# Pacing of the GPSIMD background DMAs (table zero-fill and expert weight loads) through the attention phase

A Trainium2 kernel in raw Bass, reviewed for correctness before it was run.

## The reference

~~~python
import numpy as np
import jax
import jax.numpy as jnp
def _softmax(x, axis=-1):
    return jax.nn.softmax(x, axis=axis)
def _gelu(x):
    return jax.nn.gelu(x, approximate=True)
def _silu(x):
    return jax.nn.silu(x)
def _sigmoid(x):
    return jax.nn.sigmoid(x)
def _layernorm(x, axis=-1, eps=1e-05):
    m = jnp.mean(x, axis=axis, keepdims=True)
    v = jnp.var(x, axis=axis, keepdims=True)
    return (x - m) / jnp.sqrt(v + eps)
def _scatter_add(tgt, idx, src, axis=0):
    return tgt.at[idx].add(src)
def _segment_sum(src, seg, n):
    return jax.ops.segment_sum(src, seg, n)
kernel_name = 'mk_sandwich_d1_jaxref_r4_2a57c9'
def setup_inputs(seed: int=0):
    np.random.seed(seed)
    _w = jnp.asarray
    def _L0_attn_setup():
        import math
        import jax, jax.numpy as jnp
        import numpy as np
        NUM_HEAD = 16
        BLOCK_SIZE = 512
        def get_slopes(n):
            def pow2(n):
                start = 2 ** (-2 ** (-(math.log2(n) - 3)))
                return [start * start ** i for i in range(n)]
            if math.log2(n).is_integer():
                return pow2(n)
            c = 2 ** math.floor(math.log2(n))
            return pow2(c) + get_slopes(2 * c)[0::2][:n - c]
        key = jax.random.key(seed)
        ks = jax.random.split(key, 5)
        B, T, C = (4, 512, 256)
        x = jax.random.normal(ks[0], (B, T, C), dtype=jnp.float32)
        Wq = 0.02 * jax.random.normal(ks[1], (C, C), dtype=jnp.float32)
        Wk = 0.02 * jax.random.normal(ks[2], (C, C), dtype=jnp.float32)
        Wv = 0.02 * jax.random.normal(ks[3], (C, C), dtype=jnp.float32)
        Wo = 0.02 * jax.random.normal(ks[4], (C, C), dtype=jnp.float32)
        return {'x': x, 'Wq': Wq, 'Wk': Wk, 'Wv': Wv, 'Wo': Wo}
    _L0_attn_in = _L0_attn_setup()
    def _L0_ffn_setup():
        import jax, jax.numpy as jnp
        import numpy as np
        B, S, H, I, E, TOP_K = (1, 512, 256, 512, 8, 2)
        key = jax.random.key(seed)
        ks = jax.random.split(key, 6)
        x = jax.random.normal(ks[0], (B, S, H), dtype=jnp.float32)
        Wr = jax.random.normal(ks[1], (H, E), dtype=jnp.float32) * (1.0 / np.sqrt(H))
        br = jnp.zeros((E,), dtype=jnp.float32)
        W1 = jax.random.normal(ks[2], (E, H, I), dtype=jnp.float32) * (1.0 / np.sqrt(H))
        W3 = jax.random.normal(ks[3], (E, H, I), dtype=jnp.float32) * (1.0 / np.sqrt(H))
        W2 = jax.random.normal(ks[4], (E, I, H), dtype=jnp.float32) * (1.0 / np.sqrt(I))
        return {'x': x, 'Wr': Wr, 'br': br, 'W1': W1, 'W3': W3, 'W2': W2}
    _L0_ffn_in = _L0_ffn_setup()
    _d = {'L0_attn_x': _L0_attn_in['x'], 'L0_attn_Wq': _L0_attn_in['Wq'], 'L0_attn_Wk': _L0_attn_in['Wk'], 'L0_attn_Wv': _L0_attn_in['Wv'], 'L0_attn_Wo': _L0_attn_in['Wo'], 'L0_ffn_Wr': _L0_ffn_in['Wr'], 'L0_ffn_br': _L0_ffn_in['br'], 'L0_ffn_W1': _L0_ffn_in['W1'], 'L0_ffn_W3': _L0_ffn_in['W3'], 'L0_ffn_W2': _L0_ffn_in['W2']}
    _x0 = _d['L0_attn_x']
    _d['L0_attn_x'] = jax.random.normal(jax.random.fold_in(jax.random.key(seed), 1), (1, 4096, 256), dtype=_x0.dtype)
    del _x0
    return _d
def reference(L0_attn_x, L0_attn_Wq, L0_attn_Wk, L0_attn_Wv, L0_attn_Wo, L0_ffn_Wr, L0_ffn_br, L0_ffn_W1, L0_ffn_W3, L0_ffn_W2):
    def _L0_attn_ref(x, Wq, Wk, Wv, Wo):
        import math
        import jax, jax.numpy as jnp
        import numpy as np
        NUM_HEAD = 16
        BLOCK_SIZE = 512
        def get_slopes(n):
            def pow2(n):
                start = 2 ** (-2 ** (-(math.log2(n) - 3)))
                return [start * start ** i for i in range(n)]
            if math.log2(n).is_integer():
                return pow2(n)
            c = 2 ** math.floor(math.log2(n))
            return pow2(c) + get_slopes(2 * c)[0::2][:n - c]
        B, T, C = x.shape
        nh, hd = (NUM_HEAD, C // NUM_HEAD)
        q = (x @ Wq).reshape(B, T, nh, hd).transpose(0, 2, 1, 3)
        k = (x @ Wk).reshape(B, T, nh, hd).transpose(0, 2, 1, 3)
        v = (x @ Wv).reshape(B, T, nh, hd).transpose(0, 2, 1, 3)
        attn = jnp.einsum('bhqd,bhkd->bhqk', q, k) / jnp.sqrt(jnp.float32(hd))
        slopes = jnp.asarray(get_slopes(nh), dtype=jnp.float32)
        bias = slopes[:, None] * (jnp.arange(T, dtype=jnp.float32) - (BLOCK_SIZE - 1))
        attn = attn + bias[None, :, None, :]
        causal = jnp.tril(jnp.ones((T, T), dtype=bool))
        masked = jnp.where(causal[None, None], attn.astype(jnp.float32), jnp.finfo(jnp.float32).min)
        probs = jax.nn.softmax(masked, axis=-1)
        out = jnp.einsum('bhqk,bhkd->bhqd', probs, v)
        out = out.transpose(0, 2, 1, 3).reshape(B, T, C)
        return out @ Wo
    def _L0_ffn_ref(x, Wr, br, W1, W3, W2):
        import jax, jax.numpy as jnp
        import numpy as np
        B, S, H, I, E, TOP_K = (1, 512, 256, 512, 8, 2)
        logits = jnp.einsum('bsh,he->bse', x, Wr) + br
        routing_weights, expert_indices = jax.lax.top_k(logits, TOP_K)
        routing_weights = jax.nn.softmax(routing_weights, axis=-1)
        c = jnp.sum(jax.nn.one_hot(expert_indices, E, dtype=x.dtype) * routing_weights[..., None], axis=-2)
        gate = jnp.einsum('bsh,ehi->besi', x, W1)
        up = jnp.einsum('bsh,ehi->besi', x, W3)
        h = jax.nn.silu(gate) * up
        y = jnp.einsum('besi,eih->besh', h, W2)
        out = jnp.einsum('bse,besh->bsh', c, y)
        return out
    x = L0_attn_x
    x = x + _layernorm(_L0_attn_ref(_layernorm(x, axis=-1), L0_attn_Wq, L0_attn_Wk, L0_attn_Wv, L0_attn_Wo), axis=-1)
    x = x + _layernorm(_L0_ffn_ref(_layernorm(x, axis=-1), L0_ffn_Wr, L0_ffn_br, L0_ffn_W1, L0_ffn_W3, L0_ffn_W2), axis=-1)
    return x
_drawn_inputs = setup_inputs
def setup_inputs(seed=0):
    import zlib
    import numpy as np
    out = dict(_drawn_inputs(seed))
    spreads = {'L0_ffn_br': (0.0, 0.1)}
    factors = {}
    for name, (base, spread) in spreads.items():
        noise = np.random.default_rng([zlib.crc32(name.encode()), seed]).standard_normal(out[name].shape)
        drawn = base * np.exp(spread * noise) if base else spread * noise
        out[name] = jnp.asarray(drawn.astype(out[name].dtype))
    for name, factor in factors.items():
        out[name] = (out[name] * factor).astype(out[name].dtype)
    return out
~~~

## The kernel before

This version passed the check below.

Parts that the change does not touch are left out, as marked.

~~~python
from contextlib import ExitStack
import concourse.bass as bass
from concourse import mybir
ALU = mybir.AluOpType
ACT = mybir.ActivationFunctionType
AX = mybir.AxisListType
F32 = mybir.dt.float32
BF16 = mybir.dt.bfloat16
I32 = mybir.dt.int32
U32 = mybir.dt.uint32
P = 128
T, C = 4096, 256
NH, HD = 16, 16
E, FF, TOPK = 8, 512, 2
KC = C // P
CH = 512
NCH = T // CH
TPC = CH // P
NT = T // P
G, HPG = 4, 4
EPS = 1e-5
ONE = 1
SCALE = HD ** -0.5
Q_PARTS = (1, 1, 2, 0, 0, 0)
K_PARTS = (0, 1, 0, 0, 1, 2)
PROD = len(Q_PARTS) * HD
MAXROW = PROD
ROWS = PROD + 6
PART_ROWS = 3 * HD
ROUTE_TILES = (TOPK * T + E * (P - 1)) // P
TILES = ROUTE_TILES + ROUTE_TILES % 2
TABLE_ROWS = (E - 1) * T + TILES * P
# ... lines 33 to 36 left out
def host_constants():
# ... lines 38 to 44 left out
    k_rows = np.ones((G, 6, HPG, T), bf16)
    for n, part in enumerate((high, mid, low)):
        k_rows[:, 3 + n] = part.reshape(G, HPG, T)
    q_rows = np.zeros((6, HPG, CH), bf16)
    q_rows[3:] = 1
    future = np.triu(np.ones((P, P), f32), 1) * f32(-1e30)
# ... lines 51 to 54 left out
class Kit:
    def __init__(self, nc, ctx):
        self.nc, self.ctx = nc, ctx
    def sb(self, name, shape, dt=F32):
        return self.ctx.enter_context(self.nc.sbuf_tensor(name, shape, dt))
    def ps(self, name, shape, dt=F32):
        return self.ctx.enter_context(self.nc.psum_tensor(name, shape, dt))
    def sem(self, name):
        return self.ctx.enter_context(self.nc.semaphore(name))
def start_at_one(eng, semaphores):
    for semaphore in semaphores:
        eng.sem_inc(semaphore, ONE)
def pass_wait(eng, passed):
    eng.sem_inc(passed, 1)
def project_phase(nc, x, wq, wk, wv, eye, q_parts, k_parts, v_aug):
    with ExitStack() as ctx:
# ... lines 71 to 87 left out
        v_ps = kit.ps("p_v_ps", [P, 2, 2, C])
        weights_in = kit.sem("p_weights_in")
        weights_ordered = kit.sem("p_weights_ordered")
        x_in = [kit.sem(f"p_x_in{s}") for s in range(2)]
# ... lines 92 to 108 left out
        STORES = 4 * 2
        LN_STEPS = 3 + 2 * 4
        @block.gpsimd
        def _(pool):
            start_at_one(pool, from_one)
            pool.dma_start(ident[:], eye).then_inc(weights_in, 16)
            for w, src in zip((*w_raw, w_sb[2]), (wq, wk, wv)):
                pool.dma_start(w[:], src.rearrange("(k p) n -> p k n", p=P)).then_inc(weights_in, 16)
            for s in range(2):
                pool.memset(v_st[s][:, :, :, HD:HD + 1], 1.0)
                last = pool.memset(v_st[s][:, :, :, HD + 1:32], 0.0)
            last.then_inc(v_ones, 1)
            pool.wait_ge(weights_in, 64)
            for w, raw in zip(w_sb, w_raw):
                for k in range(KC):
# ... lines 124 to 127 left out
        def _(sp):
# ... lines 129 to 131 left out
            with sp.Fori(0, NCH // 2) as it:
                for s in range(2):
# ... lines 134 to 139 left out
                    for t in range(4):
                        sp.wait_ge(split_done, n * 4 + (t + 1) + ONE)
                        pass_wait(sp, passed)
                        store = (q_parts, k_parts)[t // 2]
                        for gg in range(2):
                            dst = store[2 * (t % 2) + gg, 0:PART_ROWS, :, bass.ds(n * CH, CH)].rearrange(
                                "(part d) h t -> (d h) part t", d=HD)
                            sp.dma_start(dst, parts[s][64 * gg:64 * gg + 64, t, :, :]).then_inc(
                                qk_stored[s], 16)
                    sp.wait_ge(v_ready, n * 2 + 2 + ONE)
                    pass_wait(sp, passed)
                    sp.dma_start(v_aug[bass.ds(n * CH, CH), :].rearrange("(j p) f -> p j f", p=P),
                                 v_st[s][:].rearrange("p j h e -> p j (h e)")).then_inc(v_stored[s], 16)
            for s in range(2):
                sp.wait_ge(qk_stored[s], 16 * STORES * NCH // 2 + ONE)
                sp.wait_ge(v_stored[s], 16 * NCH // 2 + ONE)
                sp.wait_ge(x_in[s], 16 * (NCH // 2 + 1))
        @block.vector
        def _(dve):
            with dve.Fori(0, NCH // 2) as it:
                for s in range(2):
# ... lines 161 to 175 left out
                    dve.wait_ge(ln, base + 3)
                    dve.wait_ge(transposed, n + ONE)
                    for j in range(TPC):
                        last = nc.vector.tensor_scalar(xn[:, j, :], x_sb[s][:, j, :], mv[:, j, 0:1],
                                                       rstd[:, j:j + 1], ALU.subtract, ALU.mult)
                    last.then_inc(xn_ready, 1)
                    for t in range(4):
# ... lines 183 to 189 left out
                        nc.vector.tensor_tensor(parts[s][:, t, 2, :], rest[:], parts[s][:, t, 1, :],
                                                ALU.subtract).then_inc(split_done, 1)
                        dve.wait_ge(split_done, n * 4 + (t + 1) + ONE)
        @block.scalar
        def _(act):
            act.wait_ge(v_ones, 1)
            with act.Fori(0, NCH // 2) as it:
                for s in range(2):
                    n = it * 2 + s
                    act.wait_ge(var_ready, n + 1)
                    nc.scalar.activation(std[:], var_eps[:], ACT.Sqrt).then_inc(std_ready, 1)
                    act.wait_ge(transposed, n + 1 + ONE)
                    act.wait_ge(v_done, n * 2 + ONE)
                    for k in range(KC):
                        last = nc.scalar.activation(xnT[:, k, :], xT_ps[:, k, :], ACT.Copy)
                    last.then_inc(xT_ready, 1)
                    act.wait_ge(qk_stored[s], it * (16 * STORES) + ONE)
                    for t in range(4):
                        act.wait_ge(qk_done, n * 4 + (t + 1))
                        nc.scalar.activation(parts[s][:, t, 0, :], qk_ps[:, t, :], ACT.Copy,
                                             scale=SCALE if t < 2 else 1.0).then_inc(high_ready, 1)
                    act.wait_ge(v_stored[s], it * 16 + ONE)
                    for u in range(2):
                        act.wait_ge(v_done, n * 2 + (u + 1) + ONE)
                        nc.scalar.activation(v_st[s][:, 2 * u:2 * u + 2, :, 0:HD],
                                             v_ps[:, u, :, :].rearrange("p j (h d) -> p j h d", h=NH),
                                             ACT.Copy).then_inc(v_ready, 1)
        @block.tensor
        def _(pe):
            pe.wait_ge(weights_in, 64)
            pe.wait_ge(weights_ordered, 1)
            with pe.Fori(0, NCH) as n:
                pe.wait_ge(xn_ready, n + 1)
                pe.wait_ge(xT_ready, n + ONE)
                for k in range(KC):
                    for j in range(TPC):
                        last = nc.tensor.transpose(xT_ps[:, k, j * P:(j + 1) * P],
                                                   xn[:, j, k * P:(k + 1) * P], ident[:])
                last.then_inc(transposed, 1)
                pe.wait_ge(xT_ready, n + 1 + ONE)
                pe.wait_ge(split_done, n * 4 + ONE)
                for t in range(4):
                    w, m = w_sb[t // 2], t % 2
                    for k in range(KC):
                        last = nc.tensor.matmul(qk_ps[:, t, :], w[:, k, m * P:(m + 1) * P], xnT[:, k, :],
                                                start=(k == 0), stop=(k == KC - 1))
                    last.then_inc(qk_done, 1)
                pe.wait_ge(v_ready, n * 2 + ONE)
                for j in range(TPC):
                    for k in range(KC):
                        last = nc.tensor.matmul(v_ps[:, j // 2, j % 2, :], xnT[:, k, j * P:(j + 1) * P],
                                                w_sb[2][:, k, :], start=(k == 0), stop=(k == KC - 1))
                    if j % 2:
                        last.then_inc(v_done, 1)
def chunk_steps(c):
    return TPC * (c + 1)
STEPS = sum(chunk_steps(c) for c in range(NCH))
UNITS = STEPS * HPG
STEP0 = [sum(chunk_steps(d) for d in range(c)) for c in range(NCH + 1)]
LEAD = 3
TURN_GAP = 4
Q_RELOAD = 16
RELOAD = 10
TAIL = 8
def max_units(c):
    return [(kc, j, hp) for kc in range(c + 1) for j in range(TPC) for hp in range(2)]
def max_unit0(c):
    return c // NCH * MAX_UNITS + sum(len(max_units(d)) for d in range(c % NCH))
MAX_UNITS = sum(len(max_units(c)) for c in range(NCH))
def turn_behind(c):
    return 0 if c % NCH == NCH - 1 else 4
def max_events(c):
    events = [("unit", c, i) for i in range(len(max_units(c % NCH)))]
    if c > 0:
        events.insert(turn_behind(c - 1), ("turn", c - 1))
    return events
def group_plan():
    deadlines = [(STEP0[c] * HPG - TAIL, max_unit0(c + 1)) for c in range(LEAD, NCH)]
    at, done = Q_RELOAD, max_unit0(LEAD)
    after = {}
    place = {}
    while deadlines:
        knot = max(deadlines, key=lambda d: (d[1] - done) / (d[0] - at))
        for m in range(done, knot[1]):
            place[m] = at + (m - done) * (knot[0] - at) // (knot[1] - done)
        deadlines = [d for d in deadlines if d[0] > knot[0]]
        at, done = knot
    at = (STEP0[NCH - 1] + TPC) * HPG + RELOAD
    for m in range(done, max_unit0(NCH + LEAD)):
        place[m] = at + (m - done) * (UNITS - TAIL - at) // (max_unit0(NCH + LEAD) - done)
    u = 0
    for c in range(LEAD, NCH + LEAD):
        for what in max_events(c):
            if what[0] == "unit":
                u = max(u, place[max_unit0(c) + what[2]])
            elif turn_behind(what[1]) == 0:
                u += TURN_GAP
            if c >= NCH and what[0] == "unit":
                u = max(u, (STEP0[NCH - 1] + TPC * (c - NCH + 1)) * HPG + RELOAD)
            u = min(u, UNITS - 1)
            after.setdefault(u, []).append(what)
    return after
def attention_phase(nc, q_parts, k_parts, v_aug, q_rows, k_rows, masks, o_dram, table, weight_loads, weights_in):
    with ExitStack() as ctx:
        kit = Kit(nc, ctx)
        SLOTS_Q, SLOTS_ST, SLOTS_P = LEAD + 1, 3, 3
        assert NCH % SLOTS_Q == 0
        PLAN = group_plan()
        IN_ORDER = [w for c in range(NCH + LEAD) for w in max_events(c)]
        EVENTS = MAX_UNITS + NCH
        assert EVENTS % 2 == 0 and STEPS % SLOTS_P == 0 and UNITS % SLOTS_ST == 0
        k_sb = kit.sb("a_k", [P, HPG, T], BF16)
        v_sb = kit.sb("a_v", [P, NT, HPG * 32])
        q_sb = [kit.sb(f"a_q{s}", [P, HPG, CH], BF16) for s in range(SLOTS_Q)]
        probs = [kit.sb(f"a_p{s}", [P, HPG, CH]) for s in range(SLOTS_P)]
        o_sb = [kit.sb(f"a_o{s}", [P, CH]) for s in range(2)]
        ZEROS = 2048
        zeros = kit.sb("a_zeros", [P, ZEROS])
        ident = kit.sb("a_ident", [P, P], BF16)
        mask_q = kit.sb("a_mask_q", [P, P], BF16)
        mask_k = kit.sb("a_mask_k", [P, P], BF16)
        part_max = kit.sb("a_part_max", [P, TPC * HPG, NCH])
        neg_max = kit.sb("a_neg_max", [P, TPC, HPG])
        max_rest = kit.sb("a_max_rest", [P, TPC, HPG])
        max_cols = kit.sb("a_max_cols", [P, TPC, HPG, 32], BF16)
        st_ps = kit.ps("a_st_ps", [P, SLOTS_ST, CH])
        mx_ps = [kit.ps(f"a_mx_ps{s}", [P, 2, CH]) for s in range(2)]
        ot_ps = kit.ps("a_ot_ps", [P, CH])
        consts_in = kit.sem("a_consts_in")
        cols_zero = kit.sem("a_cols_zero")
        zeros_ready = kit.sem("a_zeros_ready")
        table_zeroed = kit.sem("a_table_zeroed")
        q_in = [kit.sem(f"a_q_in{s}") for s in range(SLOTS_Q)]
        k_in = [kit.sem(f"a_k_in{n}") for n in range(NCH)]
        v_in = [kit.sem(f"a_v_in{n}") for n in range(NCH)]
        scores_ready = kit.sem("a_scores_ready")
        probs_ready = kit.sem("a_probs_ready")
        pv_done = kit.sem("a_pv_done")
        o_copied = kit.sem("a_o_copied")
        o_stored = [kit.sem(f"a_o_stored{s}") for s in range(2)]
        max_ready = kit.sem("a_max_ready")
        max_reduced = kit.sem("a_max_reduced")
        max_step = kit.sem("a_max_step")
        cols_ready = kit.sem("a_cols_ready")
        turned = kit.sem("a_turned")
        rows_written = kit.sem("a_rows_written")
        passed = kit.sem("a_passed")
        from_one = (scores_ready, *o_stored, o_copied)
        block = ctx.enter_context(nc.Block())
        Q_LOAD, K_LOAD = 7 * 16, 4 * 16
        MAX_STEPS = 4
        EVENT = {what: n for n, what in enumerate(IN_ORDER)}
        def load_q(eng, g, c):
            dst, tok = q_sb[c % SLOTS_Q], slice(c * CH, (c + 1) * CH)
            done = q_in[c % SLOTS_Q]
            for r, part in enumerate(Q_PARTS):
                eng.dma_start(dst[r * HD:(r + 1) * HD, :, :],
                              q_parts[g, part * HD:(part + 1) * HD, :, tok]).then_inc(done, 16)
            eng.dma_start(dst[PROD:ROWS, :, :], q_rows).then_inc(done, 16)
        def load_k(eng, g, n):
            tok = slice(n * CH, (n + 1) * CH)
            for r0, r1 in ((0, 2 * HD), (2 * HD, PART_ROWS), (PART_ROWS, PROD)):
                eng.dma_start(k_sb[r0:r1, :, tok], k_parts[g, 0:r1 - r0, :, tok]).then_inc(k_in[n], 16)
            eng.dma_start(k_sb[PROD:ROWS, :, tok], k_rows[g, :, :, tok]).then_inc(k_in[n], 16)
            eng.dma_start(v_sb[:, n * TPC:(n + 1) * TPC, :],
                          v_aug[tok, :].rearrange("(b p) (g f) -> g p b f", p=P, g=G)[g]).then_inc(v_in[n], 16)
        @block.gpsimd
        def _(pool):
            start_at_one(pool, from_one)
            pool.dma_start(ident[:], masks[0]).then_inc(consts_in, 16)
            pool.dma_start(mask_q[:], masks[1]).then_inc(consts_in, 16)
            pool.dma_start(mask_k[:], masks[2]).then_inc(consts_in, 16)
            pool.memset(max_cols[:], 0.0).then_inc(cols_zero, 1)
            pool.memset(zeros[:], 0.0).then_inc(zeros_ready, 1)
            pool.wait_ge(zeros_ready, 1)
            flat = table.rearrange("(p r) c -> p (r c)", p=P)
            for f in range(0, flat.shape[1], ZEROS):
                pool.dma_start(flat[:, f:f + ZEROS], zeros[:]).then_inc(table_zeroed, 16)
            for dst, src in weight_loads:
                pool.dma_start(dst, src).then_inc(weights_in, 16)
            pool.wait_ge(table_zeroed, 16 * (flat.shape[1] // ZEROS))
        @block.sync
        def _(sp):
            def store_o(g, c):
                sp.wait_ge(o_copied, g * NCH + (c + 1) + ONE)
                pass_wait(sp, passed)
                sp.dma_start(o_dram[g, :, c * CH:(c + 1) * CH], o_sb[c % 2][:]).then_inc(o_stored[c % 2], 16)
            for c in range(LEAD):
                load_q(sp, 0, c)
                load_k(sp, 0, c)
            for n in range(LEAD, NCH):
                load_k(sp, 0, n)
            with sp.Fori(0, G) as g:
                nxt = (g + 1) % G
                for c in range(NCH):
                    sp.wait_ge(scores_ready, g * UNITS + STEP0[c] * HPG + ONE)
                    pass_wait(sp, passed)
                    load_q(sp, g if c + LEAD < NCH else nxt, (c + LEAD) % NCH)
                    if c > 0:
                        store_o(g, c - 1)
                for n in range(NCH):
                    last_step = STEP0[NCH - 1] + TPC * (n + 1)
                    sp.wait_ge(scores_ready, g * UNITS + last_step * HPG + ONE)
                    pass_wait(sp, passed)
                    sp.wait_ge(pv_done, g * STEPS + last_step)
                    pass_wait(sp, passed)
                    load_k(sp, nxt, n)
                store_o(g, NCH - 1)
            for s in range(2):
                sp.wait_ge(o_stored[s], 16 * G * NCH // 2 + ONE)
            for s in range(SLOTS_Q):
                sp.wait_ge(q_in[s], Q_LOAD * (G * NCH // SLOTS_Q + (1 if s < LEAD else 0)))
            for n in range(NCH):
                sp.wait_ge(k_in[n], K_LOAD * (G + 1))
                sp.wait_ge(v_in[n], 16 * (G + 1))
        @block.tensor
        def _(pe):
            pe.wait_ge(consts_in, 48)
            def wait_slot(g, n):
                if n < 2:
                    return
                what, c, *i = IN_ORDER[n - 2]
                if what == "unit":
                    pe.wait_ge(max_reduced, g * MAX_UNITS + (max_unit0(c) + i[0] + 1))
                else:
                    pe.wait_ge(rows_written, (g * NCH + (c + 1)) * HPG)
            def max_unit(slot, c, kc, j, hp):
                diagonal = kc == c % NCH
                width = (j + 1) * P if diagonal else CH
                for hh in range(2):
                    h = 2 * hp + hh
                    last = nc.tensor.matmul(mx_ps[slot][:, hh, 0:width], q_sb[c % SLOTS_Q][0:ROWS, h, j * P:(j + 1) * P],
                                            k_sb[0:ROWS, h, kc * CH:kc * CH + width], start=True, stop=not diagonal)
                    if diagonal:
                        last = nc.tensor.matmul(mx_ps[slot][:, hh, width - P:width], ident[:], mask_q[:],
                                                start=False, stop=True)
                last.then_inc(max_ready, 1)
            def turn(slot):
                for j in range(TPC):
                    last = nc.tensor.matmul(mx_ps[slot][:, 0, j * P:(j + 1) * P],
                                            max_cols[:, j, :, :].rearrange("p h e -> p (h e)"), ident[:],
                                            start=True, stop=True)
                last.then_inc(turned, 1)
            def max_event(g, what, c, i=None):
                n = EVENT[(what, c) if i is None else (what, c, i)]
                if what == "unit":
                    kc, j, hp = max_units(c % NCH)[i]
                    if i == 0:
                        pe.wait_ge(q_in[c % SLOTS_Q], (g * (NCH // SLOTS_Q) + (c // SLOTS_Q + 1)) * Q_LOAD)
                    if kc == c % NCH and j == 0 and hp == 0:
                        pe.wait_ge(k_in[kc], (g + (c // NCH + 1)) * K_LOAD)
                    wait_slot(g, n)
                    max_unit(n % 2, c, kc, j, hp)
                else:
                    wait_slot(g, n)
                    pe.wait_ge(cols_ready, g * NCH + (c + 1))
                    turn(n % 2)
            for c in range(LEAD):
                for what in max_events(c):
                    max_event(0, *what)
            with pe.Fori(0, G) as g:
                def pv(c, b):
                    n = TPC * c
                    q0 = max(0, b - n) * P
                    s = STEP0[c] + b
                    if b == 0:
                        pe.wait_ge(o_copied, g * NCH + c + ONE)
                    if b >= n and c == b // TPC and b % TPC == 0:
                        pe.wait_ge(v_in[c], (g + 1) * 16)
                    pe.wait_ge(probs_ready, g * UNITS + (s + 1) * HPG)
                    for h in range(HPG):
                        last = nc.tensor.matmul(ot_ps[32 * h:32 * h + 32, q0:CH], v_sb[:, b, 32 * h:32 * h + 32],
                                                probs[s % SLOTS_P][:, h, q0:CH], start=(b == 0),
                                                stop=(b == n + TPC - 1))
                    last.then_inc(pv_done, 1)
                pending = None
                for c in range(NCH):
                    pe.wait_ge(rows_written, (g * NCH + (c + 1)) * HPG)
                    for i in range(HPG * chunk_steps(c)):
                        b, h = divmod(i, HPG)
                        u = STEP0[c] * HPG + i
                        j = b - TPC * c
                        q0 = max(0, j) * P
                        if u >= SLOTS_ST:
                            pe.wait_ge(probs_ready, g * UNITS + (u - SLOTS_ST + 1))
                        last = nc.tensor.matmul(st_ps[:, u % SLOTS_ST, q0:CH], k_sb[0:ROWS, h, b * P:(b + 1) * P],
                                                q_sb[c % SLOTS_Q][0:ROWS, h, q0:CH], start=True, stop=(j < 0))
                        if j >= 0:
                            last = nc.tensor.matmul(st_ps[:, u % SLOTS_ST, q0:q0 + P], ident[:], mask_k[:],
                                                    start=False, stop=True)
                        last.then_inc(scores_ready, 1)
                        if h == 2 and pending is not None:
                            pv(*pending)
                        if h == 3:
                            pending = (c, b)
                        for what in PLAN.get(u, ()):
                            max_event(g, *what)
                pv(*pending)
        @block.scalar
        def _(act):
            def write_rows(g, c):
                slot = EVENT["turn", c] % 2
                act.wait_ge(turned, g * NCH + (c + 1))
                for h in range(HPG):
                    nc.scalar.activation(q_sb[c % SLOTS_Q][MAXROW:MAXROW + 3, h, :],
                                         mx_ps[slot][32 * h:32 * h + 3, 0, :], ACT.Copy).then_inc(rows_written, 1)
            for c in range(LEAD - 1):
                write_rows(0, c)
            with act.Fori(0, G) as g:
                def copy_out(c):
                    act.wait_ge(pv_done, g * STEPS + (STEP0[c] + chunk_steps(c)))
                    act.wait_ge(o_stored[c % 2], (g * (NCH // 2) + c // 2) * 16 + ONE)
                    nc.scalar.activation(o_sb[c % 2][:], ot_ps[:], ACT.Copy).then_inc(o_copied, 1)
                for c in range(NCH):
                    for i in range(HPG * chunk_steps(c)):
                        b, h = divmod(i, HPG)
                        s = STEP0[c] + b
                        q0 = max(0, b - TPC * c) * P
                        act.wait_ge(scores_ready, g * UNITS + (s * HPG + h + 1) + ONE)
                        if h == 0 and s >= SLOTS_P:
                            act.wait_ge(pv_done, g * STEPS + (s - SLOTS_P + 1))
                        nc.scalar.activation(probs[s % SLOTS_P][:, h, q0:CH], st_ps[:, (s * HPG + h) % SLOTS_ST, q0:CH],
                                             ACT.Exp).then_inc(probs_ready, 1)
                        if c > 0 and i == 4:
                            copy_out(c - 1)
                        for what, chunk, *_ in PLAN.get(s * HPG + h, ()):
# ... lines 516 to 519 left out
        def _(dve):
            def reduce_units(g, c):
                for i, (kc, j, hp) in enumerate(max_units(c % NCH)):
                    width = (j + 1) * P if kc == c % NCH else CH
                    dve.wait_ge(max_ready, g * MAX_UNITS + (max_unit0(c) + i + 1))
# ... lines 525 to 559 left out
def combine_phase(nc, x, wo, wr, br, eye, tri, tile_starts, o_dram, x1, xs_dram, place, weight, tile_expert, tile_row):
    with ExitStack() as ctx:
# ... lines 562 to 609 left out
        pos_ps = kit.ps("c_pos_ps", [P, TPC + 1, E])
        weights_in = kit.sem("c_weights_in")
        o_in = [kit.sem(f"c_o_in{s}") for s in range(2)]
        x_in = [kit.sem(f"c_x_in{n}") for n in range(NCH)]
# ... lines 614 to 634 left out
        LAST = NCH + 2
        TR_USES = [(kind, m, jj) for n in range(LAST) for kind, m in (("x2", n - 2), ("o", n)) if 0 <= m < NCH
                   for jj in range(2)]
        TR_USE = {use: number for number, use in enumerate(TR_USES)}
        @block.sync
        def _(sp):
# ... lines 641 to 643 left out
            def load_x(n):
                sp.dma_start(x1[:, n * TPC:(n + 1) * TPC, :], x[n * CH:(n + 1) * CH, :].rearrange(
                    "(j p) c -> p j c", p=P)).then_inc(x_in[n], 16)
            sp.dma_start(ident[:], eye).then_inc(weights_in, 16)
            load_o(0)
            sp.dma_start(wo_sb[:], wo.rearrange("(k p) n -> p k n", p=P)).then_inc(weights_in, 16)
            sp.dma_start(wr_sb[:], wr.rearrange("(k p) n -> p k n", p=P)).then_inc(weights_in, 16)
            load_o(1)
            sp.dma_start(br_sb[:], br.partition_broadcast(P)).then_inc(weights_in, 16)
            sp.dma_start(tri_sb[:], tri).then_inc(weights_in, 16)
            sp.dma_start(starts_sb[:], tile_starts.partition_broadcast(P)).then_inc(weights_in, 16)
            load_x(0)
            load_x(1)
# ... lines 657 to 675 left out
        def _(pe):
# ... lines 677 to 685 left out
            def turn_pair(kind, m, jj):
# ... lines 687 to 693 left out
                for j in (2 * jj, 2 * jj + 1):
                    src = xn2[:, m * TPC + j, :] if kind == "x2" else o_norm[:, j, :]
                    for k in range(KC):
                        last = nc.tensor.transpose(tr_ps[jj][:, j % 2, k * P:(k + 1) * P], src[:, k * P:(k + 1) * P],
                                                   ident[:])
                last.then_inc(tr_turned, 1)
            def multiply(kind, m, dst, srcT, w, done):
                for jj in range(2):
                    pe.wait_ge(tr_copied, TR_USE[kind, m, jj] + 1)
                    for j in (2 * jj, 2 * jj + 1):
                        for k in range(KC):
                            last = nc.tensor.matmul(dst[:, j, :], srcT[:, j, k * P:(k + 1) * P], w[:, k, :],
                                                    start=(k == 0), stop=(k == KC - 1))
                last.then_inc(done, 1)
            def count(m):
                pe.wait_ge(both_ready, m + 1)
                if m >= 1:
                    pe.wait_ge(pos_ready, m)
                flat = both[:].rearrange("p j e -> p (j e)")
                out = pos_ps[:].rearrange("p j e -> p (j e)")
                nc.tensor.matmul(out, tri_sb[:], flat, start=True, stop=False)
                for back in range(1, TPC + 1):
                    last = nc.tensor.matmul(out[:, back * E:], ones[:], flat[:, 0:(TPC + 1 - back) * E], start=False,
                                            stop=(back == TPC))
                last.then_inc(counted, 1)
            pe.wait_ge(weights_in, 6 * 16)
            pe.wait_ge(ones_ready, 1)
            turn_o(0, 0)
# ... lines 722 to 747 left out
        def _(act):
            def copy_pair(kind, m, jj):
                if m >= 1 and jj == 0:
                    act.wait_ge(logits_done if kind == "x2" else att_done, m)
                act.wait_ge(tr_turned, TR_USE[kind, m, jj] + 1)
                dst = x2T if kind == "x2" else o_nT
                nc.scalar.activation(dst[:, 2 * jj:2 * jj + 2, :], tr_ps[jj][:], ACT.Copy).then_inc(tr_copied, 1)
            for n in range(LAST):
                if n >= 2:
# ... lines 757 to 768 left out
        def _(dve):
            st = Steps(dve, step, 0)
            def divide(n):
                if n >= 1:
                    dve.wait_ge(tr_turned, TR_USE["o", n - 1, 1] + 1)
                for j in range(TPC):
                    dve.wait_ge(o_turned, n * TPC + (j + 1))
                    st.link(nc.vector.reciprocal(recip[:, j, :], o_ps[j % 2][:, :, HD]))
                    nc.vector.tensor_tensor(o_norm[:, j, :].rearrange("p (h d) -> p h d", h=NH),
                                            o_ps[j % 2][:, :, 0:HD],
                                            recip[:, j, :].unsqueeze(2).broadcast_to([P, NH, HD]),
                                            ALU.mult).then_inc(o_divided, 1)
            def variance(src, k):
                for j in range(TPC):
                    last = nc.vector.bn_stats(stats[:, j, :], src[:, j, :])
                st.link(last)
                for j in range(TPC):
                    last = nc.vector.bn_aggr(mv[:, j, :], stats[:, j, :])
                st.link(last)
                nc.vector.tensor_scalar_add(var_eps[k][:], mv[:, :, 1], EPS).then_inc(ln_var, 1)
            def norm(dst, src, k, n):
                dve.wait_ge(ln_std, 2 * n + k + 1)
                st.link(nc.vector.reciprocal(rstd[:], std[k][:]))
                for j in range(TPC):
                    last = nc.vector.tensor_scalar(dst[:, j, :], src[:, j, :], mv[:, j, 0:1], rstd[:, j:j + 1],
                                                   ALU.subtract, ALU.mult)
                return last
# ... lines 796 to 814 left out
            def locate(m):
# ... lines 816 to 825 left out
                nc.vector.tensor_copy(x_place[:, :, here], x_place_f[:, :, here]).then_inc(places_ready, 1)
            dve.wait_ge(weights_in, 6 * 16)
            dve.wait_ge(ones_ready, 1)
            for n in range(LAST):
# ... lines 830 to 869 left out
            wide = [P, TOPK * NT, E - 1]
            flat = x_place_f[:].rearrange("p k t -> p (k t)")
            st.link(nc.vector.tensor_tensor(behind[:], regions[:, 1:E].unsqueeze(1).broadcast_to(wide),
                                            flat.unsqueeze(2).broadcast_to(wide), ALU.is_le))
            st.link(nc.vector.tensor_tensor(behind[:], behind[:], skip[:, 0:E - 1].unsqueeze(1).broadcast_to(wide),
                                            ALU.mult))
            st.link(nc.vector.tensor_reduce(place_f[:], behind[:], AX.X, ALU.add))
            nc.vector.tensor_tensor(place[:].rearrange("p k t -> p (k t)"), flat, place_f[:], ALU.subtract)
            dve.wait_ge(exp_ready, 1)
            st.link(nc.vector.tensor_scalar_add(denom[:], ex[:], 1.0))
            st.link(nc.vector.reciprocal(weight[:, 0, :], denom[:]))
            nc.vector.tensor_tensor(weight[:, 1, :], ex[:], weight[:, 0, :], ALU.mult)
def experts_phase(nc, eye, w1_sb, w3_sb, w2_sb, weights_in, weights_count, tile_expert, tile_row, xs_dram, ys_dram):
    with ExitStack() as ctx:
        kit = Kit(nc, ctx)
        FC = FF // P
# ... lines 886 to 914 left out
        def _(sp):
# ... lines 916 to 940 left out
            for s in range(2):
                sp.wait_ge(y_stored[s], 16 * TILES // 2 + ONE)
        @block.gpsimd
        def _(pool):
            start_at_one(pool, from_one)
        @block.tensor
        def _(pe):
            pe.wait_ge(ident_in, 16)
            pe.wait_ge(weights_in, weights_count)
            def turn_x(n, s):
                pe.wait_ge(x_in[s], (n + (2 - s)) * 8)
# ... lines 952 to 1027 left out
        def _(dve):
# ... lines 1029 to 1038 left out
            def copy_y(n, s):
                dve.wait_ge(y_done, n + 1)
                dve.wait_ge(y_stored[s], (n - s) * 8 + ONE)
                nc.vector.tensor_copy(ys[s][:], y_ps[:]).then_inc(y_copied, 1)
            copy_xT(0, 0, False)
# ... lines 1044 to 1060 left out
def gather_phase(nc, x1, place, weight, ys_dram, out):
    with ExitStack() as ctx:
        kit = Kit(nc, ctx)
        SLOTS = 4
# ... lines 1065 to 1081 left out
        ROWS_IN = TPC * TOPK * 16
        STEPS_HERE = 5
# ... lines 1084 to 1141 left out
def block_program(nc, x, wq, wk, wv, wo, wr, br, w1, w3, w2, eye, tri, tile_starts, q_rows, k_rows, masks, out):
    x = x.rearrange("b t c -> (b t) c")
    out = out.rearrange("b t c -> (b t) c")
    q_parts = nc.dram_tensor("q_parts", [G, PART_ROWS, HPG, T], BF16).ap()
    k_parts = nc.dram_tensor("k_parts", [G, PART_ROWS, HPG, T], BF16).ap()
    v_aug = nc.dram_tensor("v_aug", [T, NH * 32], F32).ap()
    o_dram = nc.dram_tensor("o_heads", [G, P, T], F32).ap()
    xs_dram = nc.dram_tensor("table_x", [TABLE_ROWS, C], F32).ap()
    ys_dram = nc.dram_tensor("table_y", [TILES * P, C], F32).ap()
    project_phase(nc, x, wq, wk, wv, eye, q_parts, k_parts, v_aug)
    with ExitStack() as ctx:
# ... lines 1153 to 1155 left out
        w2_sb = kit.sb("w2", [P, FF // P, E * C])
        weights_in = kit.sem("expert_weights_in")
        loads = [(w1_sb[:, :, e * FF:(e + 1) * FF], w1[e].rearrange("(k p) f -> p k f", p=P)) for e in range(E)]
        loads += [(w3_sb[:, :, e * FF:(e + 1) * FF], w3[e].rearrange("(k p) f -> p k f", p=P)) for e in range(E)]
        loads += [(w2_sb[:, :, e * C:(e + 1) * C], w2[e].rearrange("(k p) c -> p k c", p=P)) for e in range(E)]
        attention_phase(nc, q_parts, k_parts, v_aug, q_rows, k_rows, masks, o_dram, xs_dram, loads, weights_in)
        x1 = kit.sb("x1", [P, NT, C])
        place = kit.sb("place", [P, TOPK, NT], U32)
# ... lines 1164 to 1166 left out
        combine_phase(nc, x, wo, wr, br, eye, tri, tile_starts, o_dram, x1, xs_dram, place, weight, tile_expert, tile_row)
        experts_phase(nc, eye, w1_sb, w3_sb, w2_sb, weights_in, 16 * len(loads), tile_expert, tile_row, xs_dram, ys_dram)
        gather_phase(nc, x1, place, weight, ys_dram, out)
INPUTS = ("L0_attn_x", "L0_attn_Wq", "L0_attn_Wk", "L0_attn_Wv", "L0_attn_Wo", "L0_ffn_Wr", "L0_ffn_br",
          "L0_ffn_W1", "L0_ffn_W3", "L0_ffn_W2")
CONSTANTS = ("eye", "tri", "tile_starts", "q_rows", "k_rows", "masks")
def kernel(**inputs):
# ... lines 1174 to 1179 left out
    for name in INPUTS + CONSTANTS:
        a = np.ascontiguousarray(inputs[name] if name in inputs else constants[name])
        arrays[name] = a
        args.append(nc.dram_tensor(name, a.shape, mybir.dt.from_np(a.dtype), kind="ExternalInput").ap())
    out = nc.dram_tensor("out", (1, T, C), F32, kind="ExternalOutput").ap()
# ... lines 1185 to 1188 left out
~~~

## The change

The attention phase also zeroes the routing table in DRAM and preloads the expert weights from the GPSIMD queue. Instead of issuing all of these DMAs at the start, the code now puts them in one list and spreads them evenly over the first three of the four head groups. Each DMA waits until the tensor engine has produced a proportional share of score units on `scores_ready`. This leaves DMA bandwidth for the first query, key and value loads, and the background traffic still finishes before the phase ends.

~~~diff
--- before.py
+++ after.py
@@ -362,13 +362,14 @@
             pool.memset(max_cols[:], 0.0).then_inc(cols_zero, 1)
             pool.memset(zeros[:], 0.0).then_inc(zeros_ready, 1)
             pool.wait_ge(zeros_ready, 1)
             flat = table.rearrange("(p r) c -> p (r c)", p=P)
-            for f in range(0, flat.shape[1], ZEROS):
-                pool.dma_start(flat[:, f:f + ZEROS], zeros[:]).then_inc(table_zeroed, 16)
-            for dst, src in weight_loads:
-                pool.dma_start(dst, src).then_inc(weights_in, 16)
-            pool.wait_ge(table_zeroed, 16 * (flat.shape[1] // ZEROS))
+            fills = [(flat[:, f:f + ZEROS], zeros[:], table_zeroed) for f in range(0, flat.shape[1], ZEROS)]
+            background = fills + [(dst, src, weights_in) for dst, src in weight_loads]
+            for n, (dst, src, done) in enumerate(background):
+                pool.wait_ge(scores_ready, (n + 1) * (G - 1) * UNITS // len(background) + ONE)
+                pool.dma_start(dst, src).then_inc(done, 16)
+            pool.wait_ge(table_zeroed, 16 * len(fills))
         @block.sync
         def _(sp):
             def store_o(g, c):
                 sp.wait_ge(o_copied, g * NCH + (c + 1) + ONE)
~~~

## The check

The check is the build for the chip, then a run in the instruction-level simulator with its race detector on. The run must end, and the outputs must be finite and agree with the reference within bounds. The ways it can end:

A. it passes
B. a data race: two accesses to the same memory (SBUF, PSUM or DRAM) that nothing orders, a PSUM bank conflict among them
C. a semaphore race: a wait that different increments can meet, or an increment or clear that is not ordered with a wait and can change what the wait sees
D. deadlock or hang: instructions wait on each other for ever, whether the build finds the cycle, the simulator stops, or the run times out
E. NaN or inf turns up in an output or on the way
F. wrong values: finite, but they differ from the reference by more than the check allows
G. a read of memory that was never written or still holds another tile's data, or an access out of bounds
H. the build refuses the kernel: no space, an operand or instruction that the hardware rules do not allow, or a check of the builder such as low-precision accumulation
I. the chip stops the program with an error

## The review, before the run

Only the GPSIMD block of `attention_phase` changes. The risks are the new waits on `scores_ready`, the counts behind `table_zeroed` and `weights_in`, and any consumer that needed the DMAs earlier.

**Wait targets.** `STEPS` is 4·(1+…+8) = 144 and `UNITS` is 576, so `(G - 1) * UNITS` is 1728. `TILES` is 72 and `TABLE_ROWS` is 28672 + 9216 = 37888. `flat` therefore has 296·256 = 75776 columns, exactly 37 fills of 2048. With 24 weight loads, `len(background)` is 61. Targets rise from 28+1 = 29 to 1728+1 = 1729. The tensor engine increments `scores_ready` once per unit, 2304 times over the four trips of `Fori(0, G)`, on top of the initial one. Every target is reached, the last before group 3 begins.

**Deadlock.** Before it has raised `scores_ready` to a new wait's target, the tensor engine must not need anything that GPSIMD issues behind that wait. The identity and mask loads, `max_cols` and `zeros` all come before the loop. The Q, K and V loads are on the sync queue. Within this phase `table_zeroed` is waited on only by GPSIMD. `weights_in` is waited on by the experts phase, after attention. There is no cycle.

**Semaphore ordering.** `scores_ready` has two incrementers: GPSIMD through `start_at_one(pool, from_one)` and the tensor engine. A target of SP or ACT on this semaphore could be ambiguous if the tensor engine could increment first. It cannot: `pe.wait_ge(consts_in, 48)` needs three DMAs that GPSIMD issues after `start_at_one`. The initial one therefore always comes first, and every threshold from 2 upward names one exact unit. SP and ACT already wait on this semaphore, and a further `wait_ge` consumes nothing. All GPSIMD waits finish before its block ends, so no later release of the semaphore can overtake them.

**Missing `pass_wait`.** The sync engine follows its loop-valued waits with `pass_wait` before a DMA, and the new code does not. The new targets are Python integers outside any `Fori`, and the DMAs have static addresses. The unchanged `pool.wait_ge(zeros_ready, 1)` before a DMA already had that form and passed. These waits also protect no data. They only delay transfers, so losing one could not expose a conflict.

**Completion counts.** Fills add 16 each to `table_zeroed`; the final wait is `16 * len(fills)` = 592, the old number. Many DMAs share the semaphore, but only the full total is awaited, which is safe. Weight loads add 16 each to `weights_in`, 384 in all, matching `16 * len(loads)`. Each tuple carries its own semaphore, so the merged loop does not mix the two.

**Buffers.** `zeros` is written once, `zeros_ready` is waited on before the first fill, and nothing rewrites it. Its last readers finish before the `table_zeroed` wait lets GPSIMD leave the block. Fills cover disjoint columns of `xs_dram`, which nothing else touches until the combine phase. The weight tiles belong to the outer context, so they do not overlap attention buffers, and the tensor engine reads them only after `pe.wait_ge(weights_in, weights_count)`. Loads still in flight at the end of attention are covered by that wait, as before.

**Shapes and numerics.** Slices, dtypes and sources are unchanged, and fills still precede weight loads. No arithmetic changes.

**Limits.** The largest immediate is 1729. Register-valued waits on this semaphore already went to 2305, though the largest static wait in view before was 1008.

The place that deserves least trust is the static wait on a semaphore that the tensor engine advances inside a hardware loop. The counts are absolute over all trips, so it holds.

A 94%, B 1%, C 2%, D 1%, E 0.3%, F 0.4%, G 0.3%, H 0.8%, I 0.2%.

Forecast: A

## The result

The version passed the check.

## Why

The pass shows that the build, the run and the race detector accepted the code. The reasons below come from reading the lines.

**Every threshold is reached.** The new wait is `pool.wait_ge(scores_ready, (n + 1) * (G - 1) * UNITS // len(background) + ONE)`. `UNITS` is 576, and 37 fills plus 24 weight loads make 61 entries. The targets therefore run from 1·1728//61 + 1 = 29 to 1728 + 1 = 1729. The tensor engine runs `last.then_inc(scores_ready, 1)` once per unit over four trips, so with the starting one the semaphore ends at 2305. A target above 2305 would have held GPSIMD for ever.

**No cycle.** In code order GPSIMD runs `start_at_one`, the three `consts_in` loads and the two memsets, and only then the paced loop. The tensor engine begins with `pe.wait_ge(consts_in, 48)`, which those earlier loads satisfy. Had the paced loop stood before these loads, GPSIMD would have waited for 29 on `scores_ready` while the tensor engine waited for `consts_in`. In the lines shown, nothing in this phase needs a fill or a weight load, except GPSIMD's own closing wait on `table_zeroed`.

**One order of increments.** GPSIMD and the tensor engine both raise `scores_ready`. The tensor engine cannot raise it until the `consts_in` loads have landed, and GPSIMD issues those after its own increment. Each value from 2 upward therefore names one unit. Without that order, a threshold of SP or ACT on this semaphore could have been met by different sets of increments.

**Each completion goes to its own semaphore.** `pool.dma_start(dst, src).then_inc(done, 16)` takes `done` from the tuple. Fills total 592 on `table_zeroed`, and `pool.wait_ge(table_zeroed, 16 * len(fills))` awaits exactly that. Loads total 384 on `weights_in`, the value passed as `16 * len(loads)`. Writing `16 * len(background)` would have asked for 976, which never comes. Sending every entry to `table_zeroed` would have starved the experts phase, and 592 could then have been reached with fills still missing.

**Late issue exposes no data.** The last fill is issued at target 37·1728//61 + 1 = 1049, and the `table_zeroed` wait keeps GPSIMD in the block until all fills have landed. In the lines shown, `zeros` is read by the fills only and is not rewritten after `zeros_ready`. Weight loads may finish at any time, because the tensor engine runs `pe.wait_ge(weights_in, weights_count)` before it uses them.

**No `pass_wait`.** The new waits have constant targets, stand outside any `Fori`, and guard no memory. The run shows that the detector accepted this form here.

**Not settled.** No timing is shown, so whether spreading the DMAs speeds anything up is unknown. The same static wait inside a `Fori`, or a static wait on another engine's loop counter that guards the data of a DMA, does not appear in the lines shown. Whether any weight load is still in flight when attention ends is not shown either.

## On a chip

The Trainium skill's SBUF page says that a GPSIMD-issued DMA needs the Q7 cores to write its descriptors and that a VectorE instruction in a 2-port mode blocks this. The paced DMAs may therefore be delayed on a chip beside VectorE's work; by the code that costs time only, because the completion counts still gate every use. Nothing shown tests on a chip how long the transfers take or whether the spreading helps.

## The review in hindsight

The forecast was right. The step that decided it was counting both sides of the new wait: targets from 29 to 1729 against 2304 unit increments plus the starting one. With that went the check that `pe.wait_ge(consts_in, 48)` depends only on DMAs issued before the paced loop, which closed the hang on `consts_in`.

The review also met the one visible difference from the sync engine's pattern, the missing `pass_wait`, and settled it by comparison with `pool.wait_ge(zeros_ready, 1)`, which stood before a DMA in the version that passed. The comparison is looser than it sounds: that wait follows GPSIMD's own memset, while the new ones follow another engine's counter that runs through a hardware loop. The second argument, that these waits guard no data, is the stronger one.

## What to carry to other kernels

When DMAs are delayed behind another engine's progress counter, compute the first and last thresholds and compare them with the counter's final value over all loop trips. Then check that the counting engine, before it has raised the counter to a new wait's threshold, needs nothing issued behind that wait, directly or through another engine. When two lists of DMAs are merged into one loop, recount each completion semaphore, and await only the full total where several DMAs in flight together share one; the Trainium skill's page on DMA warns that an intermediate value does not tell which bytes have landed.
